# Rework of the layer norm's tail, the residual copy and the FFN clip across GpSimd and VectorE, without the `settled` waits

A Trainium2 kernel in raw Bass, reviewed for correctness before it was run.

## The reference

~~~python
import numpy as np
import jax
import jax.numpy as jnp
def _softmax(x, axis=-1):
    return jax.nn.softmax(x, axis=axis)
def _gelu(x):
    return jax.nn.gelu(x, approximate=True)
def _silu(x):
    return jax.nn.silu(x)
def _sigmoid(x):
    return jax.nn.sigmoid(x)
def _layernorm(x, axis=-1, eps=1e-05):
    m = jnp.mean(x, axis=axis, keepdims=True)
    v = jnp.var(x, axis=axis, keepdims=True)
    return (x - m) / jnp.sqrt(v + eps)
def _scatter_add(tgt, idx, src, axis=0):
    return tgt.at[idx].add(src)
def _segment_sum(src, seg, n):
    return jax.ops.segment_sum(src, seg, n)
kernel_name = 'mk_decoder_preln_d1_seqx_r8_a8ec4a'
def setup_inputs(seed: int=0):
    np.random.seed(seed)
    _w = jnp.asarray
    def _rec_inputs():
        import jax
        import jax.numpy as jnp
        _rk = jax.random.key(seed)
        x = -0.0002928 + 1 * jax.random.normal(jax.random.fold_in(_rk, 1), (128, 64, 128), jnp.float32)
        _lenS = 64 - jax.random.randint(jax.random.fold_in(_rk, 7), (128,), 0, max(1, 64 // 4) + 1, jnp.int32)
        _lenS2 = 64 - jax.random.randint(jax.random.fold_in(_rk, 8), (128,), 0, max(1, 64 // 4) + 1, jnp.int32)
        _ctx_1024P = jax.random.normal(jax.random.fold_in(_rk, 11), (128, 16, 128), jnp.float32)
        _ctx_1024c = jax.random.dirichlet(jax.random.fold_in(_rk, 511), 0.3 * jnp.ones((16,), jnp.float32), (128, 64))
        _ctx_1024t = jnp.einsum('bsk,bkd->bsd', _ctx_1024c, _ctx_1024P)
        _ctx_1024t = _ctx_1024t * jax.lax.rsqrt(jnp.mean(jnp.square(_ctx_1024t)) + 1e-12) * 0.953939
        ctx_1024 = -1.39393e-06 + 0.999914 * (_ctx_1024t + 0.3 * jax.random.normal(jax.random.fold_in(_rk, 611), (128, 64, 128), jnp.float32))
        return (x, ctx_1024)
    x, ctx_1024 = _rec_inputs()
    def _L0_attn_setup():
        import jax, jax.numpy as jnp
        import numpy as np
        NUM_HEADS = 16
        HEAD_DIM = 64
        NEG_INF = -1000000000.0
        def rotary_embedding(x, seq_len, head_dim):
            positions = jnp.arange(seq_len)
            dim_pairs = jnp.arange(0, head_dim, 2)
            freqs = 1.0 / 10000.0 ** (dim_pairs / head_dim)
            angles = positions[:, None] * freqs[None, :]
            cos = jnp.cos(angles)[:, None, :]
            sin = jnp.sin(angles)[:, None, :]
            x1 = x[..., ::2]
            x2 = x[..., 1::2]
            out1 = x1 * cos - x2 * sin
            out2 = x1 * sin + x2 * cos
            return jnp.stack([out1, out2], axis=-1).reshape(x.shape)
        key = jax.random.key(seed)
        k1, k2, k3 = jax.random.split(key, 3)
        batch, seq_len, embed_dim = (2, 256, 128)
        x = jax.random.normal(k1, (batch, seq_len, embed_dim), dtype=jnp.float32)
        W_qkv = jax.random.normal(k2, (embed_dim, 3 * NUM_HEADS * HEAD_DIM), dtype=jnp.float32) * 0.02
        W_out = jax.random.normal(k3, (NUM_HEADS * HEAD_DIM, embed_dim), dtype=jnp.float32) * 0.02
        return {'x': x, 'W_qkv': W_qkv, 'W_out': W_out}
    _L0_attn_all = _L0_attn_setup()
    _L0_attn_in = {k: v for k, v in _L0_attn_all.items() if k in ('W_qkv', 'W_out')}
    del _L0_attn_all
    def _L0_xattn_setup():
        import jax, jax.numpy as jnp
        import numpy as np
        DIM = 128
        NUM_HEADS = 16
        HEAD_DIM = DIM // NUM_HEADS
        key = jax.random.key(seed)
        ks = jax.random.split(key, 11)
        B, N, C = (2, 256, DIM)
        s = 1.0 / np.sqrt(C)
        inp = {'q': jax.random.normal(ks[0], (B, N, C), jnp.float32), 'k': jax.random.normal(ks[1], (B, N, C), jnp.float32), 'v': jax.random.normal(ks[2], (B, N, C), jnp.float32), 'Wq': jax.random.normal(ks[3], (C, C), jnp.float32) * s, 'bq': jnp.zeros((C,), jnp.float32), 'Wk': jax.random.normal(ks[4], (C, C), jnp.float32) * s, 'bk': jnp.zeros((C,), jnp.float32), 'Wv': jax.random.normal(ks[5], (C, C), jnp.float32) * s, 'bv': jnp.zeros((C,), jnp.float32), 'Wo': jax.random.normal(ks[6], (C, C), jnp.float32) * s, 'bo': jnp.zeros((C,), jnp.float32)}
        return inp
    _L0_xattn_all = _L0_xattn_setup()
    _L0_xattn_in = {k: v for k, v in _L0_xattn_all.items() if k in ('Wq', 'bq', 'Wk', 'bk', 'Wv', 'bv', 'Wo', 'bo')}
    del _L0_xattn_all
    def _L0_ffn_setup():
        import jax, jax.numpy as jnp
        import numpy as np
        MAX_VAL = 100.0
        key = jax.random.key(seed)
        k1, k2, k3 = jax.random.split(key, 3)
        B, S, D_IN, D_OUT = (4, 1024, 128, 128)
        x = jax.random.normal(k1, (B, S, D_IN), dtype=jnp.float32)
        weights = jax.random.normal(k2, (D_OUT, D_IN), dtype=jnp.float32)
        scale = jnp.ones((D_OUT,), dtype=jnp.float32)
        bias = jax.random.normal(k3, (D_OUT,), dtype=jnp.float32)
        return {'x': x, 'weights': weights, 'scale': scale, 'bias': bias}
    _L0_ffn_all = _L0_ffn_setup()
    _L0_ffn_in = {k: v for k, v in _L0_ffn_all.items() if k in ('weights', 'scale', 'bias')}
    del _L0_ffn_all
    return {'x': x, 'ctx_1024': ctx_1024, 'L0_attn_W_qkv': _L0_attn_in['W_qkv'], 'L0_attn_W_out': _L0_attn_in['W_out'], 'L0_xattn_Wq': _L0_xattn_in['Wq'], 'L0_xattn_bq': _L0_xattn_in['bq'], 'L0_xattn_Wk': _L0_xattn_in['Wk'], 'L0_xattn_bk': _L0_xattn_in['bk'], 'L0_xattn_Wv': _L0_xattn_in['Wv'], 'L0_xattn_bv': _L0_xattn_in['bv'], 'L0_xattn_Wo': _L0_xattn_in['Wo'], 'L0_xattn_bo': _L0_xattn_in['bo'], 'L0_ffn_weights': _L0_ffn_in['weights'], 'L0_ffn_scale': _L0_ffn_in['scale'], 'L0_ffn_bias': _L0_ffn_in['bias']}
def reference(x, ctx_1024, L0_attn_W_qkv, L0_attn_W_out, L0_xattn_Wq, L0_xattn_bq, L0_xattn_Wk, L0_xattn_bk, L0_xattn_Wv, L0_xattn_bv, L0_xattn_Wo, L0_xattn_bo, L0_ffn_weights, L0_ffn_scale, L0_ffn_bias):
    import jax
    import jax.numpy as jnp
    def _L0_attn_ref(x, W_qkv, W_out):
        import jax, jax.numpy as jnp
        import numpy as np
        NUM_HEADS = 16
        HEAD_DIM = 64
        NEG_INF = -1000000000.0
        def rotary_embedding(x, seq_len, head_dim):
            positions = jnp.arange(seq_len)
            dim_pairs = jnp.arange(0, head_dim, 2)
            freqs = 1.0 / 10000.0 ** (dim_pairs / head_dim)
            angles = positions[:, None] * freqs[None, :]
            cos = jnp.cos(angles)[:, None, :]
            sin = jnp.sin(angles)[:, None, :]
            x1 = x[..., ::2]
            x2 = x[..., 1::2]
            out1 = x1 * cos - x2 * sin
            out2 = x1 * sin + x2 * cos
            return jnp.stack([out1, out2], axis=-1).reshape(x.shape)
        batch, seq_len, embed_dim = x.shape
        qkv = jnp.einsum('bse,ef->bsf', x, W_qkv)
        qkv = qkv.reshape(batch, seq_len, 3, NUM_HEADS, HEAD_DIM)
        q, k, v = (qkv[:, :, 0], qkv[:, :, 1], qkv[:, :, 2])
        q = rotary_embedding(q, seq_len, HEAD_DIM)
        k = rotary_embedding(k, seq_len, HEAD_DIM)
        scale = 1.0 / jnp.sqrt(jnp.asarray(HEAD_DIM, dtype=x.dtype))
        scores = jnp.einsum('bqhd,bkhd->bhqk', q, k) * scale
        mask = jnp.tril(jnp.ones((seq_len, seq_len), dtype=bool))[None, None, :, :]
        scores = jnp.where(mask, scores, NEG_INF)
        weights = jax.nn.softmax(scores, axis=-1)
        out = jnp.einsum('bhqk,bkhd->bqhd', weights, v)
        out = out.reshape(batch, seq_len, NUM_HEADS * HEAD_DIM)
        return jnp.einsum('bsf,fe->bse', out, W_out)
    def _L0_xattn_ref(q, k, v, Wq, bq, Wk, bk, Wv, bv, Wo, bo):
        import jax, jax.numpy as jnp
        import numpy as np
        DIM = 128
        NUM_HEADS = 16
        HEAD_DIM = DIM // NUM_HEADS
        B, Nq, C = q.shape
        Nkv = k.shape[1]
        H, D = (NUM_HEADS, HEAD_DIM)
        qh = (q @ Wq.T + bq).reshape(B, Nq, H, D).transpose(0, 2, 1, 3)
        kh = (k @ Wk.T + bk).reshape(B, Nkv, H, D).transpose(0, 2, 1, 3)
        vh = (v @ Wv.T + bv).reshape(B, Nkv, H, D).transpose(0, 2, 1, 3)
        scale = D ** (-0.5)
        attn = jax.nn.softmax(jnp.einsum('bhqd,bhkd->bhqk', qh, kh) * scale, axis=-1)
        out = jnp.einsum('bhqk,bhkd->bhqd', attn, vh)
        out = out.transpose(0, 2, 1, 3).reshape(B, Nq, C)
        return out @ Wo.T + bo
    def _L0_ffn_ref(x, weights, scale, bias):
        import jax, jax.numpy as jnp
        import numpy as np
        MAX_VAL = 100.0
        w = (weights >= 0.0).astype(x.dtype) * 2.0 - 1.0
        y = jnp.einsum('bsi,oi->bso', x, w)
        y = y * scale + bias
        y = jnp.clip(y, -MAX_VAL, MAX_VAL)
        return y
    x = x + _L0_attn_ref(_layernorm(x, axis=-1), L0_attn_W_qkv, L0_attn_W_out)
    x = x + _L0_xattn_ref(_layernorm(x, axis=-1), ctx_1024, ctx_1024, L0_xattn_Wq, L0_xattn_bq, L0_xattn_Wk, L0_xattn_bk, L0_xattn_Wv, L0_xattn_bv, L0_xattn_Wo, L0_xattn_bo)
    x = x + _L0_ffn_ref(_layernorm(x, axis=-1), L0_ffn_weights, L0_ffn_scale, L0_ffn_bias)
    return x
_drawn_inputs = setup_inputs
def setup_inputs(seed=0):
    import zlib
    import numpy as np
    out = dict(_drawn_inputs(seed))
    spreads = {'L0_xattn_bq': (0.0, 0.353),
     'L0_xattn_bk': (0.0, 0.8),
     'L0_xattn_bv': (0.0, 0.1),
     'L0_xattn_bo': (0.0, 0.1),
     'L0_ffn_scale': (1.0, 0.2)}
    factors = {}
    for name, (base, spread) in spreads.items():
        noise = np.random.default_rng([zlib.crc32(name.encode()), seed]).standard_normal(out[name].shape)
        drawn = base * np.exp(spread * noise) if base else spread * noise
        out[name] = jnp.asarray(drawn.astype(out[name].dtype))
    for name, factor in factors.items():
        out[name] = (out[name] * factor).astype(out[name].dtype)
    return out
~~~

## The kernel before

This version passed the check below.

~~~python
from contextlib import ExitStack
import numpy as np
import concourse.bass as bass
from concourse import mybir
F32 = mybir.dt.float32
BF16 = mybir.dt.bfloat16
ALU = mybir.AluOpType
ACT = mybir.ActivationFunctionType
AX_X = mybir.AxisListType.X
P = 128
D = 128
SEQ = 64
NB = P // SEQ
H = 16
PAIRS = H // 2
HD = 64
CHD = D // H
F = H * HD
BANK = 512
GROUP = 4
EPS = 1e-5
CLIP = 100.0
MASKED = -1e30
def decoder_layer(nc, x, ctx_in, w_q, w_k, w_v, w_o, c_wq, c_wk, c_wv, c_wo, c_bq, c_bk, c_bv,
                  c_bo, f_w, f_scale, f_bias, ident_in, mask_in, rope_in, group_in, out):
    NT = x.shape[0] // P
    FIRST_STEP, LAST_STEP = -1, NT + 2
    LOOP_FROM, LOOP_TO = 4, NT - 2
    with ExitStack() as ctx:
        def sb(name, shape, dt=F32):
            return ctx.enter_context(nc.sbuf_tensor(name, shape, dt))
        def sem(name):
            return ctx.enter_context(nc.semaphore(name))
        slot = [ctx.enter_context(nc.psum_tensor(f"slot{i}", [P, 2 * BANK], F32)) for i in range(3)]
        bank = [ctx.enter_context(nc.psum_tensor(f"bank{i}", [P, BANK], F32)) for i in range(2)]
        wq = sb("wq", [P, F])
        wk = sb("wk", [P, F])
        wv = sb("wv", [P, 2, F // 2])
        wo = sb("wo", [P, PAIRS, D])
        cwq = sb("cwq", [P, D])
        cwk = sb("cwk", [P, D])
        cwv = sb("cwv", [P, 2, D // 2])
        cwo = sb("cwo", [P, D])
        cbq = sb("cbq", [P, 1])
        cbk = sb("cbk", [P, 1])
        cbv = sb("cbv", [P, D // 2])
        cbo = sb("cbo", [P, D])
        fw_raw = sb("fw_raw", [P, D])
        fw = sb("fw", [P, D])
        fscale = sb("fscale", [P, D])
        fbias = sb("fbias", [P, D])
        ident = sb("ident", [P, P])
        ident_b = sb("ident_b", [P, P], BF16)
        mask_f = sb("mask_f", [P, BANK])
        mask_b = sb("mask_b", [P, BANK], BF16)
        rope_c = sb("rope_c", [P, HD])
        rope_s = sb("rope_s", [P, HD])
        gmask = sb("gmask", [P, GROUP])
        jmask = sb("jmask", [P, GROUP])
        neg_half = sb("neg_half", [P, 1])
        eps = sb("eps", [P, 1])
        x_in = [sb(f"x_in{i}", [P, D]) for i in range(2)]
        c_in = [sb(f"c_in{i}", [P, D]) for i in range(2)]
        x_res = [sb(f"x_res{i}", [P, D]) for i in range(2)]
        stats = [sb(f"stats{i}", [P, 6]) for i in range(3)]
        mv = [sb(f"mv{i}", [P, 2]) for i in range(3)]
        veps = [sb(f"veps{i}", [P, 1]) for i in range(3)]
        rstd = [sb(f"rstd{i}", [P, 1]) for i in range(3)]
        xn = sb("xn", [P, D])
        xnT = sb("xnT", [P, P])
        q_cos = sb("q_cos", [P, F])
        q_sin = sb("q_sin", [P, F])
        k_cos = sb("k_cos", [P, F])
        k_sin = sb("k_sin", [P, F])
        q_rot = sb("q_rot", [P, F])
        k_rot = sb("k_rot", [P, F])
        qT = sb("qT", [P, PAIRS, P])
        k_bd = sb("k_bd", [P, PAIRS, NB, 2, SEQ])
        v_bd = [sb(f"v_bd{i}", [P, NB, PAIRS, 2, HD]) for i in range(2)]
        probs = sb("probs", [P, H, SEQ])
        pmax = sb("pmax", [P, H])
        psum_ = sb("psum_", [P, H])
        pinv = sb("pinv", [P, H])
        pT = sb("pT", [P, PAIRS, P])
        o = sb("o", [P, F])
        oT = sb("oT", [P, PAIRS, P])
        x1 = sb("x1", [P, D])
        x1_bo = [sb(f"x1_bo{i}", [P, D]) for i in range(2)]
        x1n = sb("x1n", [P, D])
        x1nT = sb("x1nT", [P, P])
        ctxT = sb("ctxT", [P, P])
        cq_g = sb("cq_g", [P, GROUP, P])
        ck_j = sb("ck_j", [P, GROUP, P])
        cv_bd = [sb(f"cv_bd{i}", [P, NB, PAIRS * D]) for i in range(2)]
        cprobs = sb("cprobs", [P, H, SEQ])
        cmax = sb("cmax", [P, H])
        csum = sb("csum", [P, H])
        cinv = sb("cinv", [P, H])
        cpT = sb("cpT", [P, PAIRS, P])
        co = sb("co", [P, D])
        coT = sb("coT", [P, P])
        x2 = sb("x2", [P, D])
        x2n = sb("x2n", [P, D])
        x2nT = sb("x2nT", [P, P])
        f_scaled = sb("f_scaled", [P, D])
        f_biased = sb("f_biased", [P, D])
        f_clipped = sb("f_clipped", [P, D])
        y = [sb(f"y{i}", [P, D]) for i in range(2)]
        weights_in = sem("weights_in")
        x_loaded = [sem(f"x_loaded{i}") for i in range(2)]
        ctx_loaded = [sem(f"ctx_loaded{i}") for i in range(2)]
        y_stored = [sem(f"y_stored{i}") for i in range(2)]
        dve_setup = sem("dve_setup")
        fw_doubled = sem("fw_doubled")
        pool_setup = sem("pool_setup")
        t_xT, t_q, t_k, t_v, t_qT, t_kT = map(sem, ["t_xT", "t_q", "t_k", "t_v", "t_qT", "t_kT"])
        t_s, t_pT, t_o, t_oT, t_out = map(sem, ["t_s", "t_pT", "t_o", "t_oT", "t_out"])
        t_x1T, t_cq, t_ctxT, t_ck, t_cv = map(sem, ["t_x1T", "t_cq", "t_ctxT", "t_ck", "t_cv"])
        t_cs, t_cpT, t_co, t_coT, t_cout = map(sem, ["t_cs", "t_cpT", "t_co", "t_coT", "t_cout"])
        t_x2T, t_ffn = map(sem, ["t_x2T", "t_ffn"])
        a_xT, a_v, a_qT, a_k, a_exp = map(sem, ["a_xT", "a_v", "a_qT", "a_k", "a_exp"])
        a_pT, a_oT, a_x1T, a_ctxT, a_cexp = map(sem, ["a_pT", "a_oT", "a_x1T", "a_ctxT", "a_cexp"])
        a_cpT, a_coT, a_x2T = map(sem, ["a_cpT", "a_coT", "a_x2T"])
        d_stats = [sem(f"d_stats{i}") for i in range(3)]
        d_mv = [sem(f"d_mv{i}") for i in range(3)]
        d_q, d_k, d_max, d_sub, d_sum, d_inv, d_o, d_x1 = map(
            sem, ["d_q", "d_k", "d_max", "d_sub", "d_sum", "d_inv", "d_o", "d_x1"])
        d_cq, d_ck, d_cv, d_cmax, d_csub, d_csum, d_cinv, d_co, d_x2, d_ffn = map(
            sem, ["d_cq", "d_ck", "d_cv", "d_cmax", "d_csub", "d_csum", "d_cinv", "d_co", "d_x2", "d_ffn"])
        g_veps = [sem(f"g_veps{i}") for i in range(3)]
        g_rstd = [sem(f"g_rstd{i}") for i in range(3)]
        g_xn = [sem(f"g_xn{i}") for i in range(3)]
        g_xres, g_q, g_k, g_x1bo, g_biased, g_clipped, g_y = map(
            sem, ["g_xres", "g_q", "g_k", "g_x1bo", "g_biased", "g_clipped", "g_y"])
        class Step:
            def __init__(self, base, off=0):
                self.base, self.off = base, off
                self.looped = not isinstance(base, int)
            def tile(self, phase):
                return Tile(self, 1 - phase)
        class Tile:
            def __init__(self, step, off):
                self.base, self.off, self.looped = step.base, step.off + off, step.looped
                self.par = (self.off if self.looped else self.base + self.off) % 2
            def __sub__(self, n):
                return Tile(self, -n)
            def __add__(self, n):
                return Tile(self, n)
            @property
            def n(self):
                return self.base + self.off
            def exists(self):
                return self.looped or 0 <= self.n < NT
        def wait(eng, s, tile):
            if tile.exists():
                eng.wait_ge(s, tile.n + 1)
        def settled(eng):
            eng.wait_ge(pool_setup, 1)
        def wait_dma(eng, sems, tile):
            if tile.exists():
                eng.wait_ge(sems[tile.par], (tile.n - tile.par) * 8 + 16)
        def run(eng, body):
            for s in range(FIRST_STEP, LOOP_FROM):
                body(Step(s))
            with eng.Fori(LOOP_FROM, LOOP_TO - 1, 2) as s:
                body(Step(s, 0))
                body(Step(s, 1))
            for s in range(LOOP_TO, LAST_STEP + 1):
                body(Step(s))
        slot_users = [
            [(2, d_sub), (1, d_k), (3, a_cpT), (2, a_oT)],
            [(1, d_q), (2, a_pT), (2, d_o), (1, a_k)],
            [(3, d_csub), (1, a_v), (1, a_qT)],
        ]
        bank_users = [
            [(1, a_xT), (3, d_cq), (4, d_ffn), (2, d_ck), (3, d_co), (2, d_x1)],
            [(3, a_x1T), (4, a_x2T), (2, a_ctxT), (2, d_cv), (3, a_coT), (3, d_x2)],
        ]
        def wait_free(eng, users, me, step):
            for back in range(1, 4 * len(users)):
                earlier = Step(step.base, step.off - (len(users) - 1 - me + back) // len(users))
                phase, s = users[(me - back) % len(users)]
                tile = earlier.tile(phase)
                if tile.exists():
                    return wait(eng, s, tile)
        load_list = [
            (wq[:], w_q), (wk[:], w_k), (wv[:], w_v), (wo[:], w_o), (cwq[:], c_wq), (cwk[:], c_wk),
            (cwv[:], c_wv), (cwo[:], c_wo), (cbq[:], c_bq), (cbk[:], c_bk),
            (cbv[0:SEQ], c_bv[0:1, :].broadcast_to([SEQ, D // 2])),
            (cbv[SEQ:P], c_bv[1:2, :].broadcast_to([SEQ, D // 2])),
            (cbo[:], c_bo.broadcast_to([P, D])), (fw_raw[:], f_w),
            (fscale[:], f_scale.broadcast_to([P, D])), (fbias[:], f_bias.broadcast_to([P, D])),
            (ident[:], ident_in), (mask_f[:], mask_in), (rope_c[:], rope_in[0]), (rope_s[:], rope_in[1]),
            (gmask[:], group_in[0]), (jmask[:], group_in[1]),
        ]
        ALL_WEIGHTS = 16 * len(load_list)
        block = ctx.enter_context(nc.Block())
        @block.sync
        def _(sp):
            def load_x(tile):
                if not tile.exists():
                    return
                wait(sp, g_xres, tile - 2)
                wait(sp, g_xn[0], tile - 2)
                sp.dma_start(x_in[tile.par][:], x[bass.ds(tile.n * P, P), :]).then_inc(x_loaded[tile.par], 16)
            def load_ctx(tile):
                if not tile.exists():
                    return
                wait(sp, t_ctxT, tile - 2)
                sp.dma_start(c_in[tile.par][:], ctx_in[bass.ds(tile.n * P, P), :]).then_inc(ctx_loaded[tile.par], 16)
            def store(tile):
                if not tile.exists():
                    return
                wait(sp, g_y, tile)
                sp.dma_start(out[bass.ds(tile.n * P, P), :], y[tile.par][:]).then_inc(y_stored[tile.par], 16)
            load_x(Step(0).tile(1))
            for dst, src in load_list:
                sp.dma_start(dst, src).then_inc(weights_in, 16)
            def step(s):
                if s.looped or s.base > FIRST_STEP:
                    store(s.tile(4))
                load_ctx(s.tile(1))
                load_x(s.tile(1) + 2)
            run(sp, step)
            for n in (NT - 2, NT - 1):
                wait_dma(sp, y_stored, Step(n).tile(1))
        @block.tensor
        def _(pe):
            mm = nc.tensor.matmul
            pe.wait_ge(weights_in, ALL_WEIGHTS)
            pe.wait_ge(dve_setup, 1)
            pe.wait_ge(pool_setup, 1)
            def scores(s):
                t = s.tile(2)
                if not t.exists():
                    return
                wait_free(pe, slot_users[0], 0, s)
                wait(pe, a_qT, t)
                wait(pe, a_k, t)
                for half in range(2):
                    cols = slice(half * BANK, (half + 1) * BANK)
                    mm(slot[0][:, cols], ident_b[:], mask_b[:], start=True, stop=False, skip_group_check=True)
                    for pair in range(half * PAIRS // 2, (half + 1) * PAIRS // 2):
                        for b in range(NB):
                            last = mm(slot[0][b * SEQ:(b + 1) * SEQ, pair * P:(pair + 1) * P],
                                      qT[:, pair, b * SEQ:(b + 1) * SEQ],
                                      k_bd[:, pair, b, :, :].rearrange("p a k -> p (a k)"),
                                      start=False, stop=True, skip_group_check=True)
                last.then_inc(t_s, 1)
            def transpose(s, phase, buf, users, me, dst, src, ready, done):
                t = s.tile(phase)
                if not t.exists():
                    return
                wait_free(pe, users, me, s)
                ready(t)
                n = len(src)
                for i, one in enumerate(src):
                    last = nc.tensor.transpose(buf[:, i * P:(i + 1) * P], one, ident[:])
                last.then_inc(done, 1)
            def qk_proj(s, w, users, me, buf, done):
                t = s.tile(1)
                if not t.exists():
                    return
                wait_free(pe, users, me, s)
                wait(pe, a_xT, t)
                for half in range(2):
                    cols = slice(half * BANK, (half + 1) * BANK)
                    last = mm(buf[:, cols], xnT[:], w[:, cols], start=True, stop=True)
                last.then_inc(done, 1)
            def v_proj(s):
                t = s.tile(1)
                if not t.exists():
                    return
                wait_free(pe, slot_users[2], 1, s)
                for b in range(NB):
                    for par in range(2):
                        last = mm(slot[2][par * SEQ:(par + 1) * SEQ, b * BANK:(b + 1) * BANK],
                                  xnT[:, b * SEQ:(b + 1) * SEQ], wv[:, par, :], start=True, stop=True,
                                  skip_group_check=True)
                last.then_inc(t_v, 1)
            def attend(s):
                t = s.tile(2)
                if not t.exists():
                    return
                wait_free(pe, slot_users[1], 2, s)
                wait(pe, a_pT, t)
                wait(pe, a_v, t)
                for pair in range(PAIRS):
                    for b in range(NB):
                        last = mm(slot[1][b * SEQ:(b + 1) * SEQ, pair * P:(pair + 1) * P],
                                  pT[:, pair, b * SEQ:(b + 1) * SEQ],
                                  v_bd[t.par][:, b, pair, :, :].rearrange("p a k -> p (a k)"),
                                  start=True, stop=True, skip_group_check=True)
                last.then_inc(t_o, 1)
            def out_proj(s):
                t = s.tile(2)
                if not t.exists():
                    return
                wait_free(pe, bank_users[0], 5, s)
                wait(pe, a_oT, t)
                for pair in range(PAIRS):
                    last = mm(bank[0][:, 0:D], oT[:, pair, :], wo[:, pair, :],
                              start=pair == 0, stop=pair == PAIRS - 1)
                last.then_inc(t_out, 1)
            def one(s, phase, users, me, out_ap, lhsT, rhs, ready, done):
                t = s.tile(phase)
                if not t.exists():
                    return
                wait_free(pe, users, me, s)
                if ready is not None:
                    wait(pe, ready, t)
                mm(out_ap, lhsT, rhs, start=True, stop=True).then_inc(done, 1)
            def cross_v(s):
                t = s.tile(2)
                if not t.exists():
                    return
                wait_free(pe, bank_users[1], 3, s)
                for b in range(NB):
                    for par in range(2):
                        last = mm(bank[1][par * SEQ:(par + 1) * SEQ, b * (D // 2):(b + 1) * (D // 2)],
                                  ctxT[:, b * SEQ:(b + 1) * SEQ], cwv[:, par, :], start=True, stop=True,
                                  skip_group_check=True)
                last.then_inc(t_cv, 1)
            def cross_scores(s):
                t = s.tile(3)
                if not t.exists():
                    return
                wait_free(pe, slot_users[2], 0, s)
                wait(pe, d_cq, t)
                wait(pe, d_ck, t)
                width = GROUP * SEQ
                for g in range(GROUP):
                    for b in range(NB):
                        last = mm(slot[2][b * SEQ:(b + 1) * SEQ, g * width:(g + 1) * width],
                                  cq_g[:, g, b * SEQ:(b + 1) * SEQ], ck_j[:, :, b * SEQ:(b + 1) * SEQ],
                                  start=True, stop=True, skip_group_check=True)
                last.then_inc(t_cs, 1)
            def cross_attend(s):
                t = s.tile(3)
                if not t.exists():
                    return
                wait_free(pe, bank_users[0], 4, s)
                wait(pe, a_cpT, t)
                wait(pe, d_cv, t)
                for pair in range(PAIRS):
                    for b in range(NB):
                        last = mm(bank[0][b * SEQ:(b + 1) * SEQ, 0:D], cpT[:, pair, b * SEQ:(b + 1) * SEQ],
                                  cv_bd[t.par][:, b, pair * D:(pair + 1) * D],
                                  start=pair == 0, stop=pair == PAIRS - 1, skip_group_check=True)
                last.then_inc(t_co, 1)
            def chunks(a):
                return [a[:, i * P:(i + 1) * P] for i in range(F // P)]
            def step(s):
                scores(s)
                transpose(s, 1, bank[0], bank_users[0], 0, None, [xn[:]], lambda t: wait(pe, g_xn[0], t), t_xT)
                transpose(s, 3, bank[1], bank_users[1], 0, None, [x1n[:]], lambda t: wait(pe, g_xn[1], t), t_x1T)
                qk_proj(s, wq, slot_users[1], 0, slot[1], t_q)
                one(s, 3, bank_users[0], 1, bank[0][:, 0:P], cwq[:], x1nT[:], a_x1T, t_cq)
                transpose(s, 4, bank[1], bank_users[1], 1, None, [x2n[:]], lambda t: wait(pe, g_xn[2], t), t_x2T)
                cross_scores(s)
                one(s, 4, bank_users[0], 2, bank[0][:, 0:D], x2nT[:], fw[:], a_x2T, t_ffn)
                qk_proj(s, wk, slot_users[0], 1, slot[0], t_k)
                c_par = s.tile(2).par
                transpose(s, 2, bank[1], bank_users[1], 2, None, [c_in[c_par][:]],
                          lambda t: wait_dma(pe, ctx_loaded, t), t_ctxT)
                transpose(s, 2, slot[1], slot_users[1], 1, None,
                          chunks(probs[:].rearrange("p h k -> p (h k)")), lambda t: wait(pe, a_exp, t), t_pT)
                one(s, 2, bank_users[0], 3, bank[0][:, 0:P], cwk[:], ctxT[:], a_ctxT, t_ck)
                v_proj(s)
                cross_v(s)
                transpose(s, 3, slot[0], slot_users[0], 2, None,
                          chunks(cprobs[:].rearrange("p h k -> p (h k)")), lambda t: wait(pe, a_cexp, t), t_cpT)
                attend(s)
                transpose(s, 1, slot[2], slot_users[2], 2, None, chunks(q_rot[:]), lambda t: wait(pe, g_q, t), t_qT)
                cross_attend(s)
                transpose(s, 2, slot[0], slot_users[0], 3, None, chunks(o[:]), lambda t: wait(pe, d_o, t), t_oT)
                transpose(s, 3, bank[1], bank_users[1], 4, None, [co[:]], lambda t: wait(pe, d_co, t), t_coT)
                transpose(s, 1, slot[1], slot_users[1], 3, None, chunks(k_rot[:]), lambda t: wait(pe, g_k, t), t_kT)
                out_proj(s)
                one(s, 3, bank_users[1], 5, bank[1][:, 0:D], coT[:], cwo[:], a_coT, t_cout)
            run(pe, step)
        @block.scalar
        def _(act):
            copy = nc.scalar.copy
            act.wait_ge(pool_setup, 1)
            def evacuate(t, dst, src, written, dst_free, done):
                if not t.exists():
                    return
                wait(act, written, t)
                wait(act, dst_free, t - 1)
                copy(dst, src).then_inc(done, 1)
            def v_blocks(t):
                if not t.exists():
                    return
                wait(act, t_v, t)
                wait(act, t_o, t - 2)
                for par in range(2):
                    rows = slice(par * SEQ, (par + 1) * SEQ)
                    last = copy(v_bd[t.par][rows, :, :, par, :].rearrange("p b r d -> p (b r) d"),
                                slot[2][rows, :].rearrange("p (r d) -> p r d", d=HD))
                last.then_inc(a_v, 1)
            def k_blocks(t):
                if not t.exists():
                    return
                wait(act, t_kT, t)
                wait(act, t_s, t - 1)
                for par in range(2):
                    rows = slice(par * SEQ, (par + 1) * SEQ)
                    last = copy(k_bd[rows, :, :, par, :].rearrange("p r b k -> p (r b) k"),
                                slot[1][rows, :].rearrange("p (r k) -> p r k", k=SEQ))
                last.then_inc(a_k, 1)
            def exponentials(t, a, ready, scale, done):
                if not t.exists():
                    return
                wait(act, ready, t)
                nc.scalar.activation(a[:], a[:], ACT.Exp, scale=scale).then_inc(done, 1)
            def wide(a):
                return a[:].rearrange("p r t -> p (r t)")
            def step(s):
                evacuate(s.tile(1), xnT[:], bank[0][:, 0:P], t_xT, t_v, a_xT)
                evacuate(s.tile(3), x1nT[:], bank[1][:, 0:P], t_x1T, t_cq, a_x1T)
                exponentials(s.tile(2), probs, d_sub, float(HD) ** -0.5, a_exp)
                evacuate(s.tile(4), x2nT[:], bank[1][:, 0:P], t_x2T, t_ffn, a_x2T)
                exponentials(s.tile(3), cprobs, d_csub, float(CHD) ** -0.5, a_cexp)
                evacuate(s.tile(2), ctxT[:], bank[1][:, 0:P], t_ctxT, t_cv, a_ctxT)
                evacuate(s.tile(2), wide(pT), slot[1][:], t_pT, t_o, a_pT)
                v_blocks(s.tile(1))
                evacuate(s.tile(3), wide(cpT), slot[0][:], t_cpT, t_co, a_cpT)
                evacuate(s.tile(1), wide(qT), slot[2][:], t_qT, t_s, a_qT)
                evacuate(s.tile(2), wide(oT), slot[0][:], t_oT, t_out, a_oT)
                evacuate(s.tile(3), coT[:], bank[1][:, 0:P], t_coT, t_cout, a_coT)
                k_blocks(s.tile(1))
            run(act, step)
        @block.vector
        def _(dve):
            tt = nc.vector.tensor_tensor
            dve.wait_ge(weights_in, ALL_WEIGHTS)
            dve.wait_ge(pool_setup, 1)
            nc.vector.tensor_copy(ident_b[:], ident[:])
            nc.vector.tensor_copy(mask_b[:], mask_f[:])
            nc.vector.tensor_scalar(fw[:], fw_raw[:], 0.0, 2.0, ALU.is_ge, ALU.mult).then_inc(fw_doubled, 1)
            dve.wait_ge(fw_doubled, 1)
            nc.vector.tensor_scalar(fw[:], fw[:], 1.0, None, ALU.subtract).then_inc(dve_setup, 1)
            def statistics(t, k, src):
                wait(dve, g_xn[k], t - 1)
                nc.vector.bn_stats(stats[k][:], src).then_inc(d_stats[k], 1)
                wait(dve, d_stats[k], t)
                settled(dve)
                nc.vector.bn_aggr(mv[k][:], stats[k][:]).then_inc(d_mv[k], 1)
            def max_and_subtract(t, s_psum, written, m, a, a_used, max_done, sub_done):
                if not t.exists():
                    return
                sv = s_psum[:].rearrange("p (h k) -> p h k", k=SEQ)
                wait(dve, written, t)
                nc.vector.tensor_reduce(m[:], sv, AX_X, ALU.max).then_inc(max_done, 1)
                wait(dve, max_done, t)
                wait(dve, a_used, t - 1)
                tt(a[:], sv, m[:].unsqueeze(2).broadcast_to([P, H, SEQ]), ALU.subtract).then_inc(sub_done, 1)
            def sums(t, a, exp_done, total, inv, sum_done, inv_done):
                if not t.exists():
                    return
                wait(dve, exp_done, t)
                nc.vector.tensor_reduce(total[:], a[:], AX_X, ALU.add).then_inc(sum_done, 1)
                wait(dve, sum_done, t)
                nc.vector.reciprocal(inv[:], total[:]).then_inc(inv_done, 1)
            def rope_products(t, buf, written, c_out, s_out, used, done):
                if not t.exists():
                    return
                v = buf[:].rearrange("p (h d) -> p h d", d=HD)
                wait(dve, written, t)
                wait(dve, used, t - 1)
                tt(c_out[:].rearrange("p (h d) -> p h d", d=HD), v,
                   rope_c[:].unsqueeze(1).broadcast_to([P, H, HD]), ALU.mult)
                tt(s_out[:].rearrange("p (h d) -> p h d", d=HD), v,
                   rope_s[:].unsqueeze(1).broadcast_to([P, H, HD]), ALU.mult).then_inc(done, 1)
            def masked_rows(t, buf, written, bias, masks, dst, used, done):
                if not t.exists():
                    return
                wait(dve, written, t)
                wait(dve, used, t - 1)
                for i in range(GROUP):
                    last = nc.vector.tensor_scalar(dst[:, i, :], buf[:, 0:P], bias[:], masks[:, i:i + 1],
                                                   ALU.add, ALU.mult)
                last.then_inc(done, 1)
            def cross_v_blocks(t):
                if not t.exists():
                    return
                wait(dve, t_cv, t)
                wait(dve, t_co, t - 2)
                for par in range(2):
                    rows = slice(par * SEQ, (par + 1) * SEQ)
                    for b in range(NB):
                        blocks = cv_bd[t.par][rows, b, :]
                        last = tt(diagonal(blocks, par * CHD), bank[1][rows, b * (D // 2):(b + 1) * (D // 2)].rearrange(
                            "p (r d) -> p r d", d=CHD), cbv[rows, :].rearrange("p (r d) -> p r d", d=CHD), ALU.add)
                last.then_inc(d_cv, 1)
            def diagonal(blocks, start):
                first = blocks[:, start:start + CHD]
                return bass.AP(first.tensor, first.offset, [first.ap[0], [D + 2 * CHD, PAIRS], [1, CHD]])
            def step(s):
                max_and_subtract(s.tile(2), slot[0], t_s, pmax, probs, t_pT, d_max, d_sub)
                rope_products(s.tile(1), slot[1], t_q, q_cos, q_sin, g_q, d_q)
                masked_rows(s.tile(3), bank[0], t_cq, cbq, gmask, cq_g, t_cs, d_cq)
                sums(s.tile(2), probs, a_exp, psum_, pinv, d_sum, d_inv)
                max_and_subtract(s.tile(3), slot[2], t_cs, cmax, cprobs, t_cpT, d_cmax, d_csub)
                t = s.tile(4)
                if t.exists():
                    wait(dve, t_ffn, t)
                    wait(dve, g_biased, t - 1)
                    tt(f_scaled[:], bank[0][:, 0:D], fscale[:], ALU.mult).then_inc(d_ffn, 1)
                rope_products(s.tile(1), slot[0], t_k, k_cos, k_sin, g_k, d_k)
                sums(s.tile(3), cprobs, a_cexp, csum, cinv, d_csum, d_cinv)
                masked_rows(s.tile(2), bank[0], t_ck, cbk, jmask, ck_j, t_cs, d_ck)
                cross_v_blocks(s.tile(2))
                t = s.tile(0)
                if t.exists():
                    wait_dma(dve, x_loaded, t)
                    statistics(t, 0, x_in[t.par][:])
                t = s.tile(2)
                if t.exists():
                    wait(dve, t_o, t)
                    wait(dve, d_inv, t)
                    wait(dve, t_oT, t - 1)
                    tt(o[:].rearrange("p (h d) -> p h d", d=HD), slot[1][:].rearrange("p (h d) -> p h d", d=HD),
                       pinv[:].unsqueeze(2).broadcast_to([P, H, HD]), ALU.mult).then_inc(d_o, 1)
                t = s.tile(3)
                if t.exists():
                    wait(dve, t_co, t)
                    wait(dve, d_cinv, t)
                    wait(dve, t_coT, t - 1)
                    tt(co[:].rearrange("p (h d) -> p h d", d=CHD),
                       bank[0][:, 0:D].rearrange("p (h d) -> p h d", d=CHD),
                       cinv[:].unsqueeze(2).broadcast_to([P, H, CHD]), ALU.mult).then_inc(d_co, 1)
                t = s.tile(2)
                if t.exists():
                    wait(dve, t_out, t)
                    wait(dve, g_xres, t)
                    wait(dve, g_xn[1], t - 1)
                    wait(dve, g_x1bo, t - 1)
                    tt(x1[:], bank[0][:, 0:D], x_res[t.par][:], ALU.add).then_inc(d_x1, 1)
                    wait(dve, d_x1, t)
                    statistics(t, 1, x1[:])
                t = s.tile(3)
                if t.exists():
                    wait(dve, t_cout, t)
                    wait(dve, g_x1bo, t)
                    wait(dve, g_xn[2], t - 1)
                    wait(dve, g_y, t - 1)
                    tt(x2[:], bank[1][:, 0:D], x1_bo[t.par][:], ALU.add).then_inc(d_x2, 1)
                    wait(dve, d_x2, t)
                    statistics(t, 2, x2[:])
            run(dve, step)
        @block.gpsimd
        def _(pool):
            tt = nc.gpsimd.tensor_tensor
            nc.gpsimd.memset(k_bd[:], 0.0)
            for i in range(2):
                nc.gpsimd.memset(v_bd[i][:], 0.0)
                nc.gpsimd.memset(cv_bd[i][:], 0.0)
            nc.gpsimd.memset(eps[:], EPS)
            nc.gpsimd.memset(neg_half[:], -0.5).then_inc(pool_setup, 1)
            pool.wait_ge(pool_setup, 1)
            def normalise(t, k, src, dst, dst_used):
                wait(pool, d_mv[k], t)
                tt(veps[k][:], mv[k][:, 1:2], eps[:], ALU.add).then_inc(g_veps[k], 1)
                wait(pool, g_veps[k], t)
                tt(rstd[k][:], veps[k][:], neg_half[:], ALU.pow).then_inc(g_rstd[k], 1)
                wait(pool, g_rstd[k], t)
                wait(pool, dst_used, t - 1)
                settled(pool)
                nc.gpsimd.tensor_scalar(dst[:], src, mv[k][:, 0:1], rstd[k][:], ALU.subtract,
                                        ALU.mult).then_inc(g_xn[k], 1)
            def rope_sum(t, c_in_, s_in_, dst, ready, used, done):
                if not t.exists():
                    return
                c, s_, d = (a[:].rearrange("p (h a i) -> p h a i", a=2, i=HD // 2) for a in (c_in_, s_in_, dst))
                wait(pool, ready, t)
                wait(pool, used, t - 1)
                tt(d[:, :, 0, :], c[:, :, 0, :], s_[:, :, 1, :], ALU.add)
                tt(d[:, :, 1, :], c[:, :, 1, :], s_[:, :, 0, :], ALU.add).then_inc(done, 1)
            def step(s):
                rope_sum(s.tile(1), q_cos, q_sin, q_rot, d_q, t_qT, g_q)
                t = s.tile(1)
                if t.exists():
                    wait_dma(pool, x_loaded, t)
                    wait(pool, d_x1, t - 2)
                    settled(pool)
                    nc.gpsimd.tensor_copy(x_res[t.par][:], x_in[t.par][:]).then_inc(g_xres, 1)
                t = s.tile(4)
                if t.exists():
                    wait(pool, d_ffn, t)
                    tt(f_biased[:], f_scaled[:], fbias[:], ALU.add).then_inc(g_biased, 1)
                    wait(pool, g_biased, t)
                    settled(pool)
                    nc.gpsimd.tensor_scalar(f_clipped[:], f_biased[:], CLIP, -CLIP, ALU.min,
                                            ALU.max).then_inc(g_clipped, 1)
                    wait(pool, g_clipped, t)
                    wait_dma(pool, y_stored, t - 2)
                    tt(y[t.par][:], f_clipped[:], x2[:], ALU.add).then_inc(g_y, 1)
                rope_sum(s.tile(1), k_cos, k_sin, k_rot, d_k, t_kT, g_k)
                t = s.tile(0)
                if t.exists():
                    normalise(t, 0, x_in[t.par][:], xn, t_xT)
                t = s.tile(2)
                if t.exists():
                    normalise(t, 1, x1[:], x1n, t_x1T)
                    wait(pool, d_x2, t - 2)
                    tt(x1_bo[t.par][:], x1[:], cbo[:], ALU.add).then_inc(g_x1bo, 1)
                t = s.tile(3)
                if t.exists():
                    normalise(t, 2, x2[:], x2n, t_x2T)
            run(pool, step)
def _constants():
    pos = np.arange(P) % SEQ
    freqs = (1.0 / 10000.0 ** (np.arange(0, HD, 2, dtype=np.float32) / np.float32(HD))).astype(np.float32)
    angles = (np.arange(SEQ, dtype=np.float32)[:, None] * freqs[None, :]).astype(np.float32)[pos]
    cos, sin = np.cos(angles).astype(np.float32), np.sin(angles).astype(np.float32)
    rope = np.stack([np.concatenate([cos, cos], 1), np.concatenate([sin, -sin], 1)])
    keys = np.arange(BANK) % SEQ
    mask = np.where(keys[None, :] <= pos[:, None], 0.0, MASKED).astype(np.float32)
    head = np.arange(P) // CHD
    groups = np.stack([head[:, None] // GROUP == np.arange(GROUP), head[:, None] % GROUP == np.arange(GROUP)])
    return np.eye(P, dtype=np.float32), mask, rope.astype(np.float32), groups.astype(np.float32)
def kernel(x, ctx_1024, L0_attn_W_qkv, L0_attn_W_out, L0_xattn_Wq, L0_xattn_bq, L0_xattn_Wk, L0_xattn_bk,
           L0_xattn_Wv, L0_xattn_bv, L0_xattn_Wo, L0_xattn_bo, L0_ffn_weights, L0_ffn_scale, L0_ffn_bias):
    import concourse.bacc as _bacc
    from concourse.bass_utils import run_bass_kernel_spmd as _run
    a = np.asarray
    B, S, _ = x.shape
    wqkv = a(L0_attn_W_qkv).reshape(D, 3, H, HD)
    qk = wqkv[:, :2].reshape(D, 2, H, HD // 2, 2).transpose(1, 0, 2, 4, 3).reshape(2, D, F)
    wv = wqkv[:, 2].reshape(D, PAIRS, 2, HD).transpose(0, 2, 1, 3).reshape(D, 2, F // 2)
    wo = a(L0_attn_W_out).reshape(PAIRS, 2 * HD, D).transpose(1, 0, 2)
    cwv = a(L0_xattn_Wv).T.reshape(D, PAIRS, 2, CHD).transpose(0, 2, 1, 3).reshape(D, 2, D // 2)
    cbv = a(L0_xattn_bv).reshape(PAIRS, 2, CHD).transpose(1, 0, 2).reshape(2, D // 2)
    ident, mask, rope, groups = _constants()
    arrays = {
        "x": a(x).reshape(B * S, D), "ctx": a(ctx_1024).reshape(B * S, D), "w_q": qk[0], "w_k": qk[1],
        "w_v": wv, "w_o": wo, "c_wq": a(L0_xattn_Wq).T, "c_wk": a(L0_xattn_Wk).T, "c_wv": cwv,
        "c_wo": a(L0_xattn_Wo).T, "c_bq": a(L0_xattn_bq).reshape(D, 1), "c_bk": a(L0_xattn_bk).reshape(D, 1),
        "c_bv": cbv, "c_bo": a(L0_xattn_bo).reshape(1, D), "f_w": a(L0_ffn_weights).T,
        "f_scale": a(L0_ffn_scale).reshape(1, D), "f_bias": a(L0_ffn_bias).reshape(1, D),
        "ident": ident, "mask": mask, "rope": rope, "groups": groups,
    }
    arrays = {f"in_{k}": np.ascontiguousarray(v) for k, v in arrays.items()}
    nc = _bacc.Bacc("TRN2", target_bir_lowering=False, num_devices=1)
    args = [nc.dram_tensor(k, v.shape, mybir.dt.from_np(v.dtype), kind="ExternalInput").ap()
            for k, v in arrays.items()]
    args.append(nc.dram_tensor("out_y", (B * S, D), F32, kind="ExternalOutput").ap())
    decoder_layer(nc, *args)
    r = _run(nc, [arrays], core_ids=[0])
    return r.results[0]["out_y"].reshape(B, S, D)
~~~

## The change

The change removes the extra `settled` waits on `pool_setup`. GpSimd's compute steps become `tensor_tensor` only: the normalisation is split into a centring step and a scaling step through a new `centred` buffer, and the residual copy becomes an add of zero. The FFN clip moves to VectorE, and GpSimd sums the second rotary product while it waits for the clip. A small add between `bn_stats` and `bn_aggr` now carries the wait on the statistics.

~~~diff
--- before.py
+++ after.py
@@ -58,15 +58,18 @@
         gmask = sb("gmask", [P, GROUP])
         jmask = sb("jmask", [P, GROUP])
         neg_half = sb("neg_half", [P, 1])
         eps = sb("eps", [P, 1])
+        zero = sb("zero", [P, 1])
+        after_stats = sb("after_stats", [P, 1])
         x_in = [sb(f"x_in{i}", [P, D]) for i in range(2)]
         c_in = [sb(f"c_in{i}", [P, D]) for i in range(2)]
         x_res = [sb(f"x_res{i}", [P, D]) for i in range(2)]
         stats = [sb(f"stats{i}", [P, 6]) for i in range(3)]
         mv = [sb(f"mv{i}", [P, 2]) for i in range(3)]
         veps = [sb(f"veps{i}", [P, 1]) for i in range(3)]
         rstd = [sb(f"rstd{i}", [P, 1]) for i in range(3)]
+        centred = sb("centred", [P, D])
         xn = sb("xn", [P, D])
         xnT = sb("xnT", [P, P])
         q_cos = sb("q_cos", [P, F])
         q_sin = sb("q_sin", [P, F])
@@ -124,15 +127,15 @@
         d_stats = [sem(f"d_stats{i}") for i in range(3)]
         d_mv = [sem(f"d_mv{i}") for i in range(3)]
         d_q, d_k, d_max, d_sub, d_sum, d_inv, d_o, d_x1 = map(
             sem, ["d_q", "d_k", "d_max", "d_sub", "d_sum", "d_inv", "d_o", "d_x1"])
-        d_cq, d_ck, d_cv, d_cmax, d_csub, d_csum, d_cinv, d_co, d_x2, d_ffn = map(
-            sem, ["d_cq", "d_ck", "d_cv", "d_cmax", "d_csub", "d_csum", "d_cinv", "d_co", "d_x2", "d_ffn"])
+        d_cq, d_ck, d_cv, d_cmax, d_csub, d_csum, d_cinv, d_co, d_x2, d_ffn, d_clipped = map(
+            sem, ["d_cq", "d_ck", "d_cv", "d_cmax", "d_csub", "d_csum", "d_cinv", "d_co", "d_x2", "d_ffn", "d_clipped"])
         g_veps = [sem(f"g_veps{i}") for i in range(3)]
         g_rstd = [sem(f"g_rstd{i}") for i in range(3)]
         g_xn = [sem(f"g_xn{i}") for i in range(3)]
-        g_xres, g_q, g_k, g_x1bo, g_biased, g_clipped, g_y = map(
-            sem, ["g_xres", "g_q", "g_k", "g_x1bo", "g_biased", "g_clipped", "g_y"])
+        g_xres, g_q, g_k, g_x1bo, g_biased, g_y = map(
+            sem, ["g_xres", "g_q", "g_k", "g_x1bo", "g_biased", "g_y"])
         class Step:
             def __init__(self, base, off=0):
                 self.base, self.off = base, off
                 self.looped = not isinstance(base, int)
@@ -153,10 +156,8 @@
                 return self.looped or 0 <= self.n < NT
         def wait(eng, s, tile):
             if tile.exists():
                 eng.wait_ge(s, tile.n + 1)
-        def settled(eng):
-            eng.wait_ge(pool_setup, 1)
         def wait_dma(eng, sems, tile):
             if tile.exists():
                 eng.wait_ge(sems[tile.par], (tile.n - tile.par) * 8 + 16)
         def run(eng, body):
@@ -444,9 +445,9 @@
             def statistics(t, k, src):
                 wait(dve, g_xn[k], t - 1)
                 nc.vector.bn_stats(stats[k][:], src).then_inc(d_stats[k], 1)
                 wait(dve, d_stats[k], t)
-                settled(dve)
+                tt(after_stats[:], eps[:], eps[:], ALU.add)
                 nc.vector.bn_aggr(mv[k][:], stats[k][:]).then_inc(d_mv[k], 1)
             def max_and_subtract(t, s_psum, written, m, a, a_used, max_done, sub_done):
                 if not t.exists():
                     return
@@ -508,8 +509,14 @@
                     wait(dve, t_ffn, t)
                     wait(dve, g_biased, t - 1)
                     tt(f_scaled[:], bank[0][:, 0:D], fscale[:], ALU.mult).then_inc(d_ffn, 1)
                 rope_products(s.tile(1), slot[0], t_k, k_cos, k_sin, g_k, d_k)
+                t = s.tile(4)
+                if t.exists():
+                    wait(dve, g_biased, t)
+                    wait(dve, g_y, t - 1)
+                    nc.vector.tensor_scalar(f_clipped[:], f_biased[:], CLIP, -CLIP, ALU.min,
+                                            ALU.max).then_inc(d_clipped, 1)
                 sums(s.tile(3), cprobs, a_cexp, csum, cinv, d_csum, d_cinv)
                 masked_rows(s.tile(2), bank[0], t_ck, cbk, jmask, ck_j, t_cs, d_ck)
                 cross_v_blocks(s.tile(2))
                 t = s.tile(0)
@@ -557,20 +564,20 @@
             for i in range(2):
                 nc.gpsimd.memset(v_bd[i][:], 0.0)
                 nc.gpsimd.memset(cv_bd[i][:], 0.0)
             nc.gpsimd.memset(eps[:], EPS)
+            nc.gpsimd.memset(zero[:], 0.0)
             nc.gpsimd.memset(neg_half[:], -0.5).then_inc(pool_setup, 1)
             pool.wait_ge(pool_setup, 1)
             def normalise(t, k, src, dst, dst_used):
                 wait(pool, d_mv[k], t)
                 tt(veps[k][:], mv[k][:, 1:2], eps[:], ALU.add).then_inc(g_veps[k], 1)
+                tt(centred[:], src, mv[k][:, 0:1].broadcast_to([P, D]), ALU.subtract)
                 wait(pool, g_veps[k], t)
                 tt(rstd[k][:], veps[k][:], neg_half[:], ALU.pow).then_inc(g_rstd[k], 1)
                 wait(pool, g_rstd[k], t)
                 wait(pool, dst_used, t - 1)
-                settled(pool)
-                nc.gpsimd.tensor_scalar(dst[:], src, mv[k][:, 0:1], rstd[k][:], ALU.subtract,
-                                        ALU.mult).then_inc(g_xn[k], 1)
+                tt(dst[:], centred[:], rstd[k][:].broadcast_to([P, D]), ALU.mult).then_inc(g_xn[k], 1)
             def rope_sum(t, c_in_, s_in_, dst, ready, used, done):
                 if not t.exists():
                     return
                 c, s_, d = (a[:].rearrange("p (h a i) -> p h a i", a=2, i=HD // 2) for a in (c_in_, s_in_, dst))
@@ -583,22 +590,20 @@
                 t = s.tile(1)
                 if t.exists():
                     wait_dma(pool, x_loaded, t)
                     wait(pool, d_x1, t - 2)
-                    settled(pool)
-                    nc.gpsimd.tensor_copy(x_res[t.par][:], x_in[t.par][:]).then_inc(g_xres, 1)
+                    tt(x_res[t.par][:], x_in[t.par][:], zero[:].broadcast_to([P, D]), ALU.add).then_inc(g_xres, 1)
                 t = s.tile(4)
                 if t.exists():
                     wait(pool, d_ffn, t)
+                    wait(pool, d_clipped, t - 1)
                     tt(f_biased[:], f_scaled[:], fbias[:], ALU.add).then_inc(g_biased, 1)
-                    wait(pool, g_biased, t)
-                    settled(pool)
-                    nc.gpsimd.tensor_scalar(f_clipped[:], f_biased[:], CLIP, -CLIP, ALU.min,
-                                            ALU.max).then_inc(g_clipped, 1)
-                    wait(pool, g_clipped, t)
+                rope_sum(s.tile(1), k_cos, k_sin, k_rot, d_k, t_kT, g_k)
+                t = s.tile(4)
+                if t.exists():
+                    wait(pool, d_clipped, t)
                     wait_dma(pool, y_stored, t - 2)
                     tt(y[t.par][:], f_clipped[:], x2[:], ALU.add).then_inc(g_y, 1)
-                rope_sum(s.tile(1), k_cos, k_sin, k_rot, d_k, t_kT, g_k)
                 t = s.tile(0)
                 if t.exists():
                     normalise(t, 0, x_in[t.par][:], xn, t_xT)
                 t = s.tile(2)
~~~

## The check

The check is the build for the chip, then a run in the instruction-level simulator with its race detector on. The run must end, and the outputs must be finite and agree with the reference within bounds. The ways it can end:

A. it passes
B. a data race: two accesses to the same memory (SBUF, PSUM or DRAM) that nothing orders, a PSUM bank conflict among them
C. a semaphore race: a wait that different increments can meet, or an increment or clear that is not ordered with a wait and can change what the wait sees
D. deadlock or hang: instructions wait on each other for ever, whether the build finds the cycle, the simulator stops, or the run times out
E. NaN or inf turns up in an output or on the way
F. wrong values: finite, but they differ from the reference by more than the check allows
G. a read of memory that was never written or still holds another tile's data, or an access out of bounds
H. the build refuses the kernel: no space, an operand or instruction that the hardware rules do not allow, or a check of the builder such as low-precision accumulation
I. the chip stops the program with an error

## The review, before the run

**`centred` (least trusted).** One [P, D] buffer serves all three `normalise` calls, while `veps`, `rstd` and `mv` have one copy per k.

- Read after write is covered. `tt(centred[:], ...)` has no increment, but the later Pool instruction that writes `rstd` increments `g_rstd[k]`, and Pool waits for it before `tt(dst[:], centred[:], ...)`. The passing version already relies on in-order Pool completion: in `rope_sum` only the second half increments, yet PE reads both halves.
- Write after read is weaker. Within one step, call k=0 reads `centred` and call k=1 overwrites it. Only `wait(pool, d_mv[1], t)` and the `veps` add lie between them. `d_mv[1]` belongs to tile s-1 and does not depend on this step's `g_xn[0]`, so only Pool program order separates the two. The same holds from k=1 to k=2.
- Both accesses cover the same 128 partitions. The Trainium skill's GPSIMD Engine Reference says each core finishes its share of one instruction before starting the next, and the hazard it names is a read of another core's partitions. A detector that demands a semaphore for every same-engine reuse would report this place.

**`f_biased`, `f_scaled`, `f_clipped`.**
- Pool writes `f_biased` after `wait(pool, d_clipped, t - 1)`. VectorE reads it after `wait(dve, g_biased, t)`.
- VectorE writes `f_clipped` after `wait(dve, g_y, t - 1)`. Pool reads it after `wait(pool, d_clipped, t)`.
- `f_scaled` keeps its `g_biased` wait at t-1. All three are closed in both directions.

**Deadlock.** In step s VectorE stops at the clip for `g_biased` of tile s-3. Before that add, Pool needs:
- `d_q` and `d_ffn`, which come earlier in VectorE's program;
- `t_qT` of tile s-1, from the previous step;
- `x_loaded` of tile s, loaded by SP in step s-2;
- `d_x1` of tile s-2 and `d_clipped` of tile s-4, from the previous step.

None lies behind the clip. Pool's `y` then needs `d_k`, which VectorE issues before the clip, and `t_kT` of tile s-1. VectorE's x2 write needs `g_y` of tile s-3, which Pool reaches without anything later from VectorE. No cycle.

**Counts.** `d_clipped` has one increment per tile, 64 in all, from VectorE only. At s=4, tile(4) is 1, so the new waits at t-1 ask for 1. Each new wait has a single producer, which cannot run past its consumer. Eleven names map to eleven semaphores, and six to six. No call to `settled` remains.

**Sources of `centred`.** `x_in` is reloaded after `g_xn[0]`, x1 is rewritten after `g_xn[1]`, and x2 after `g_xn[2]` and `g_y`. Each read of a source by the centring step precedes the matching `g_xn` increment on Pool. `mv[k]` is rewritten only after `statistics` waits for `g_xn[k]` of t-1.

**`after_stats`.** Nothing reads it. Successive writes are separated by VectorE's own `d_stats` waits. The add takes the `d_stats` wait and `bn_aggr` follows it in the queue, so `stats` is complete. `eps` is ready because VectorE waits for `pool_setup` at the start.

**Initialisation.** `zero` is set before the memset that increments `pool_setup`, and Pool waits for that. `centred` is written before every read.

**Moved `y` add.** x2 of that tile is visible to Pool through the previous step's `d_mv[2]` wait. The store still waits for `g_y`.

**Shapes and legality.** Broadcasting [P, 1] to [P, D] gives a step-0 free dimension, the form VectorE already uses. All operands are fp32 SBUF tiles, GpSimd touches no PSUM, and `centred` adds 512 bytes per partition. The VectorE `tensor_scalar` with immediates resembles the setup one, and `masked_rows` already puts loop-valued waits in front of that operation.

**Numerics.** `(src - mean) * rstd` is the same pair of operations, adding zero is exact, and the clip is unchanged.

Chances: A 69%, B 18%, C 2%, D 3%, E 1%, F 2%, G 1%, H 3%, I 1%.
Forecast: A.

## The result

The version failed with a data race.

~~~text
RaceCondition: Single-core race (core 0)
WRITE(centred) without proper synchronization with prior op READ(centred) which is Pool instruction #35, but this WRITE is only synchronized with Pool instructions through #34.
Prior Instruction I-2680 :  PL TensorTensor wait:S[t_xT]>=2 out=[dt.float32@xn_set:[[128, 128], [1, 128]]] in=[dt.float32@centred_set:[[128, 128], [1, 128]], dt.float32@rstd0_set:[[1, 128], [0, 128]]] op=AluOpType.mult  update:S[g_xn0]++1
Current Instruction I-2683 :  PL TensorTensor out=[dt.float32@centred_set:[[128, 128], [1, 128]]] in=[dt.float32@x1_set:[[128, 128], [1, 128]], dt.float32@mv1_set:[[2, 128], [0, 128]]] op=AluOpType.subtract 
~~~

## The repair

A later version passed the same check. Against the failing version:

~~~diff
--- before.py
+++ after.py
@@ -68,7 +68,7 @@
         mv = [sb(f"mv{i}", [P, 2]) for i in range(3)]
         veps = [sb(f"veps{i}", [P, 1]) for i in range(3)]
         rstd = [sb(f"rstd{i}", [P, 1]) for i in range(3)]
-        centred = sb("centred", [P, D])
+        centred = [sb(f"centred{i}", [P, D]) for i in range(3)]
         xn = sb("xn", [P, D])
         xnT = sb("xnT", [P, P])
         q_cos = sb("q_cos", [P, F])
@@ -571,12 +571,12 @@
             def normalise(t, k, src, dst, dst_used):
                 wait(pool, d_mv[k], t)
                 tt(veps[k][:], mv[k][:, 1:2], eps[:], ALU.add).then_inc(g_veps[k], 1)
-                tt(centred[:], src, mv[k][:, 0:1].broadcast_to([P, D]), ALU.subtract)
+                tt(centred[k][:], src, mv[k][:, 0:1].broadcast_to([P, D]), ALU.subtract)
                 wait(pool, g_veps[k], t)
                 tt(rstd[k][:], veps[k][:], neg_half[:], ALU.pow).then_inc(g_rstd[k], 1)
                 wait(pool, g_rstd[k], t)
                 wait(pool, dst_used, t - 1)
-                tt(dst[:], centred[:], rstd[k][:].broadcast_to([P, D]), ALU.mult).then_inc(g_xn[k], 1)
+                tt(dst[:], centred[k][:], rstd[k][:].broadcast_to([P, D]), ALU.mult).then_inc(g_xn[k], 1)
             def rope_sum(t, c_in_, s_in_, dst, ready, used, done):
                 if not t.exists():
                     return
~~~

## Which parts matter

Each of these was run through the same check:

- only the part of the repair at lines 574 to 574 (from `tt(centred[:], src, mv[k][:, 0:1].broadcast_to([P, D]), ALU.subtract)`) of the failing version: was refused by the build ("AssertionError: tensor_tensor free size mismatch: AP[0] has 1 elements per partition, AP[1] has 128 elements per partition /   line 617, in _: run(pool, step) /   line 165, in run: body(Step(s))")
- only the part of the repair at lines 579 to 579 (from `tt(dst[:], centred[:], rstd[k][:].broadcast_to([P, D]), ALU.mult).then`) of the failing version: was refused by the build ("AssertionError: tensor_tensor free size mismatch: AP[0] has 128 elements per partition, AP[1] has 1 elements per partition /   line 617, in _: run(pool, step) /   line 165, in run: body(Step(s))")
- the repair without its part at lines 71 to 71 (from `centred = sb("centred", [P, D])`) of the failing version: was refused by the build ("AssertionError: tensor_tensor free size mismatch: AP[0] has 1 elements per partition, AP[1] has 128 elements per partition /   line 617, in _: run(pool, step) /   line 165, in run: body(Step(s))")

## Why

**The fault.** The change gives `normalise` a scratch buffer, `centred = sb("centred", [P, D])`, and uses this one copy in all three calls. `veps[k]`, `rstd[k]` and `mv[k]` have a copy per k. In the passing version each call wrote its own destination directly from `src`, so the three calls shared no scratch.

Two lines collide. `tt(dst[:], centred[:], rstd[k][:].broadcast_to([P, D]), ALU.mult)` reads the buffer at the end of one call. `tt(centred[:], src, mv[k][:, 0:1].broadcast_to([P, D]), ALU.subtract)` overwrites it in the next call.

**Which calls the message names.** The prior instruction reads `rstd0` and waits for `t_xT` to reach 2. The wait is `wait(pool, dst_used, t - 1)` and asks for n + 1, so t - 1 is tile 1 and t is tile 2. `tile(0)` has offset +1, so this is step s=1, in the straight-line steps before the loop. There `tile(2)` has offset -1, which is tile 0. The current instruction, with `x1` and `mv1`, is therefore the k=1 call for tile 0, the first k=1 call there is.

**What orders them.**
- Pool's last wait on its own work before the read is `wait(pool, g_rstd[k], t)`. It covers Pool up to the `pow`. The tool calls the multiply #35, so the `pow`, the compute instruction before it in Pool's code, is probably its #34.
- The multiply increments `g_xn[0]`, but Pool does not wait for that.
- The k=1 call then waits for `d_mv[1]` of tile 0. VectorE's chain to it includes the wait for `g_xn[0]` of tile 1, made in `statistics(t, 0, ...)` of the same step. It contains no wait for `g_xn[0]` of tile 2.

So nothing but Pool's program order puts the write after the read, and the detector does not count that.

The k=0 call of tile 1 after that of tile 0 does not race. VectorE waits for `g_xn[0]` of t-1 before `bn_stats`, so `d_mv[0]` carries the ordering. From k=1 to k=2 within a step the code has the same gap as from k=0 to k=1. The detector stopped earlier, so that place was not reported.

**The repair.** `centred` becomes a list of three, and the two `tt` lines index it by k. The next write of `centred[k]` then follows `d_mv[k]` of its tile. `statistics` reaches that only after `wait(dve, g_xn[k], t - 1)`, which the earlier multiply increments. This is a real ordering, not a silenced report. The read after write inside a call stays covered by `g_rstd[k]`, because the `centred` write comes before the `pow` in Pool's queue.

The three changed lines belong together. Every partial form tried was refused by the build with "tensor_tensor free size mismatch", because each of them left `centred` a single tensor while one or both `tt` lines indexed it by k. Those runs say nothing about the race itself.

The repair leaves `zero`, `after_stats`, the moved clip, `d_clipped`, the moved `y` add and the removed `settled` waits as they were, and that version passes. They have nothing to do with the failure.

A smaller repair would be `wait(pool, g_xn[k], t)` at the end of `normalise` with the single buffer (not run).

**Not settled.** How the tool numbers Pool instructions is not shown, so #34 is placed by adjacency.

## On a chip

Probably only the checker objects: the Trainium skill's GPSIMD Engine Reference says a core starts the next instruction when it has finished its share of the last, and the stale reads it reports concern partitions that a different core wrote. Here both instructions cover the same 128 partitions, so each core overwrites only what it has itself finished reading. The page does not state a guarantee for this reuse, and no run on a chip is shown.

## The review in hindsight

The review named the exact cause and forecast A. It put `centred` first, found that `d_mv[1]` "does not depend on this step's `g_xn[0]`, so only Pool program order separates the two", and added that a detector demanding a semaphore "would report this place". It then gave B 18%.

The wrong step was to weigh the place by how Pool cores work, when the check is a race detector.

The precedent given for the read after write, "The passing version already relies on in-order Pool completion: in `rope_sum` only the second half increments", holds there but does not carry over to the write after read. In `rope_sum`'s case PE waits on a semaphore raised by a later instruction, which covers the earlier one. At `centred` no wait covers the multiply at all.

The passing code showed the difference. It waits on its own engine's work at each dependent step: `wait(pool, g_veps[k], t)`, `wait(pool, g_rstd[k], t)`, `wait(pool, g_biased, t)`, `wait(pool, g_clipped, t)`. It also gave `veps` and `rstd` one copy per k, so their reuse is ordered through `g_xn[k]` and `d_mv[k]`.

The other closings, on the clip hand-over, counts, deadlock and numerics, agree with the repaired version passing.

## What to carry to other kernels

When a helper called several times per step gains a scratch buffer, trace the last read in one call to the first write in the next, and name the semaphore wait between them. Program order on one engine did not satisfy this race detector, even for instructions on the same partitions. An increment after the read does not order the overwrite until the overwriting engine waits on it, directly or through a chain of other engines. If the neighbouring buffers have one copy per call, a new buffer with a single copy is the place to look.
